# A change to a kernel

A Trainium2 kernel in raw Bass. Each change is traced through the code before it is run; then its result is given, and at the end why.

## The inputs

From the reference program:

~~~python
kernel_name = 'mk_gnn_preln_d4_gnn_r16_90c6fb'
~~~

The reference program's inputs, by name, type and shape:

~~~text
x: float32 [3125, 64]
src: int32 [100000]
dst: int32 [100000]
edge_attr_32: float32 [100000, 32]
edge_attr_64: float32 [100000, 64]
L0_gnn_Wq: float32 [3, 64, 64]
L0_gnn_bq: float32 [3, 64]
L0_gnn_Wk: float32 [3, 64, 64]
L0_gnn_bk: float32 [3, 64]
L0_gnn_Wv: float32 [3, 64, 64]
L0_gnn_bv: float32 [3, 64]
L0_gnn_We: float32 [3, 64, 64]
L0_gnn_Ws: float32 [3, 64, 64]
L0_gnn_bs: float32 [3, 64]
L0_gnn_ln_gamma: float32 [2, 64]
L0_gnn_ln_beta: float32 [2, 64]
L2_gnn_weight: float32 [96, 64]
L2_gnn_bias: float32 [64]
L3_gnn_W: float32 [64, 64]
L3_gnn_attn_l: float32 [64]
L3_gnn_attn_r: float32 [64]
L3_gnn_bias: float32 [64]
~~~

## The kernel

This version passes the check below. Parts that the changes do not touch are left out, as marked.

~~~python
import concourse.bass as bass
from concourse import mybir
from contextlib import ExitStack, contextmanager
N, E, D, D32, L = 3125, 100000, 64, 32, 3
P = 128
NB = (N + P - 1) // P
NP = NB * P
BT = 2
NG = -(-E // (BT * P))
T = NG + NB - 1
WIN_BATCHES = [45] * 8 + [30, 15, 10]
NC = 784
EP = NC * P
G4 = 2
NG4 = NC // G4
WIN = 16
NW4 = NP // WIN
NQ = 5
Q4 = -(-(NG4 + NW4) // NQ)
T4 = NQ * Q4
# ... lines 21 to 27 stand in the diff
WIN_N = [BT * n for n in WIN_BATCHES]
NWIN = len(WIN_BATCHES)
WMAX = max(WIN_N)
QN = -(-P // BT) * BT
R_SLOTS = 110
RBAT = R_SLOTS // BT
RW = 162
XO = D32 + D
# ... lines 36 to 42 stand in the diff
BIG = 1e30
assert sum(ADJ_N) == T4 and NBAT == T and NB % 5 == 0 and WIN_T0[8] == 8 * WMAX
f32, i32, u16, bf16 = mybir.dt.float32, mybir.dt.int32, mybir.dt.uint16, mybir.dt.bfloat16
ALU = mybir.AluOpType
ACT = mybir.ActivationFunctionType
AX = mybir.AxisListType
ET = mybir.EngineType
class Steps:
    def __init__(self, eng, sem):
        self.eng, self.sem, self.base, self.n = eng, sem, 0, 0
    def link(self, ins):
        ins.then_inc(self.sem, 1)
        self.n += 1
        self.eng.wait_ge(self.sem, self.base + self.n)
    def enter(self, i, per):
        self.start, self.per = self.n, per
        self.base, self.n = i * per + self.start, 0
    def leave_body(self):
        assert self.n == self.per, (self.n, self.per)
    def leave(self, trips):
        self.base, self.n = 0, self.start + trips * self.per
@contextmanager
def phase(nc, names):
    with ExitStack() as c:
        sems = {n: c.enter_context(nc.semaphore(n)) for n in names.split()}
        with nc.Block() as block:
            yield block, sems
        nums = sorted(s.num for s in sems.values())
        at = [k for k in range(len(nums)) if not k or nums[k] != nums[k - 1] + 1] + [len(nums)]
# ... lines 72 to 81 stand in the diff
    light, last = 196, NBAT - 4
    weigh = lambda k: 36 * min(k, light) + 100 * max(0, k - light) if l < 2 else k
    return share_weighed(ADJ_N[l], weigh(min(j, last)), weigh(min(j + 1, last)), weigh(last))
def share_weighed(n, a, b, of):
    return range(n * a // of, n * b // of)
class Words:
    def __init__(self, at, end):
        self.at, self.end = at, end
    def take(self, n):
        o = self.at
        self.at += n
        assert self.at <= self.end, (self.at, self.end)
        return o
def build(nc, a, out):
    x_d, src_d, dst_d, at_d = a["x"], a["src"], a["dst"], a["attr"]
    xt_t = nc.dram_tensor("node_table", (NP, D), f32).ap()
    xl_t = nc.dram_tensor("last_node_table", (NP, D + 2), f32).ap()
    res_t = nc.dram_tensor("residual", (NP, D), f32).ap()
    row_t = nc.dram_tensor("slot_rows", (ROWS, P), bf16).ap()
    at_v = at_d.rearrange("(g q p) f -> g p q f", q=BT, p=P)
    blk = lambda t: t.rearrange("(b p) f -> p b f", p=P)
    ctx = ExitStack()
    with ctx:
        sb = lambda n, s, d: ctx.enter_context(nc.sbuf_tensor(n, s, d))
        LOW, HIGH = NB * NP // 2, 8400
        arena = sb("arena", [P, LOW + HIGH], f32)
# ... lines 108 to 112 left out
        identz = sb("identz", [P, 2 * P], bf16)
        identb = identz[:, 0:P]
        stage = sb("stage", [P, 2000], f32)
        adj_t = nc.dram_tensor("edge_counts", (P, NB * NP), bf16).ap()
# ... lines 117 to 120 left out
        def V(off, *shape, dt=f32, parts=P):
            n = 1
            for s in shape:
                n *= s
            words = n if dt in (f32, i32) else (n + 1) // 2
            v = arena[0:parts, off:off + words]
            if dt != f32:
                v = v.bitcast(dt)
            if n % 2 and dt not in (f32, i32):
                v = v[:, 0:n]
            if len(shape) == 2:
                v = v.rearrange("p (a b) -> p a b", b=shape[1])
            if len(shape) == 3:
                v = v.rearrange("p (a b c) -> p a b c", b=shape[1], c=shape[2])
            return v
        def A(off, *shape, dt=f32, parts=P):
            return V(LOW + off, *shape, dt=dt, parts=parts)
# ... lines 138 to 140 left out
        KEY4 = V(high.take(T4 * G4), T4, G4)
        LO4 = V(high.take(T4 * G4 // 2), T4, G4, dt=u16)
        iota1 = V(high.take(IW // 2), IW, dt=u16)
        w4 = high.take(T4)
        w4row = V(w4, T4, dt=i32, parts=1)
        flag_row = arena[32:33, w4:w4 + T4].bitcast(i32)
# ... lines 147 to 156 left out
        CFD = V(rows4, ROWS, parts=1)
        crow, brow = [arena[32 * q:32 * q + 1, rows4:rows4 + T].bitcast(i32) for q in (1, 2)]
        CBD = V(mem.take(ROWS // 2 + 1), ROWS + ROWS % 2, dt=bf16, parts=1)
        LKS = V(mem.take(ROWS // 2 + 1), ROWS + 2 - ROWS % 2, dt=bf16, parts=1)
# ... lines 161 to 169 left out
        layer_mem = mem.at
        bc = lambda v, n=D: v.unsqueeze(2).to_broadcast([v.shape[0], v.shape[1], n])
# ... lines 172 to 178 left out
        def norm_dve(dve, st, s, X, Y, call=1, tmp=A(5200, NB, D), stat=A(3225 + 1920, 2, NB)):
# ... lines 180 to 183 left out
            st.link(dve.tensor_tensor(tmp, Y, Y, ALU.mult))
            st.link(dve.tensor_reduce(ST2, tmp, AX.X, ALU.add))
# ... lines 186 to 192 left out
        tmp = Words(layer_mem, LOW + 3225)
        with phase(nc, "qp ldd ldx ldw lds cst cio cnt gi ms p1 p2 p3 p4 c1 c2 c3 c4 mm mc st var std h row tr key ktr kc wr") as (block, s):
            FD = V(tmp.take(NG), NG, dt=i32)
            F4 = V(tmp.take(NG4), NG4, dt=i32)
            FS = V(tmp.take(NG), NG)
            FS4 = V(tmp.take(NG4), NG4)
            CIO = V(tmp.take(max(NG, NG4)), max(NG, NG4))
            JK = V(tmp.take(NG), NG)
            QROW = V(tmp.take(QN), QN, parts=1)
            QP = V(tmp.take(1), 1)
            SLI = V(tmp.take(NC), NC, dt=i32)
            TC, TC4 = V(tmp.take(NWIN), NWIN), V(tmp.take(NQ), NQ)
            CNT, CNT4 = V(tmp.take(NWIN), NWIN), V(tmp.take(NQ), NQ)
            GI, GI4 = V(tmp.take(NWIN), NWIN, dt=i32), V(tmp.take(NQ), NQ, dt=i32)
            LO, LOW4 = V(tmp.take(NWIN), NWIN), V(tmp.take(NQ), NQ)
            TB = V(tmp.take(NWIN), NWIN)
            DG = V(tmp.take(NWIN * P), NWIN, P, dt=i32)
            SG = V(tmp.take(NWIN * P), NWIN, P, dt=i32)
            DF = V(tmp.take(NWIN * P), NWIN, P)
            DZ = V(tmp.take(NWIN * P), NWIN, P)
            SF = V(tmp.take(NWIN * P), NWIN, P)
            DB = V(tmp.take(NWIN * P // 2), NWIN, P, dt=bf16)
            D4 = V(tmp.take(NQ * G4 * P), NQ, G4 * P, dt=i32)
            S4 = V(tmp.take(NQ * G4 * P), NQ, G4 * P, dt=i32)
            H4 = V(tmp.take(NQ * G4 * P), NQ, G4 * P, dt=i32)
            r4, k4 = tmp.take(max(NQ * G4 * P, NB * D)), tmp.take(max(NQ * G4 * P, NB * D))
            R4, K4 = V(r4, NQ, G4 * P), V(k4, NQ, G4 * P)
            X0, XT = V(r4, NB, D), V(k4, NB, D)
            FR, LR = V(tmp.take(ROWS), ROWS, parts=1), V(tmp.take(ROWS), ROWS, parts=1)
            WH = V(tmp.take(ROWS), ROWS, parts=1)
# ... lines 223 to 228 stand in the diff
            @block.sync
            def _(sp):
                sp.dma_start(FD, a["first_dst"].rearrange("(o n) -> o n", o=1).to_broadcast([P, NG])).then_inc(s["ldd"], 16)
                sp.dma_start(F4, a["first_dst4"].rearrange("(o n) -> o n", o=1).to_broadcast([P, NG4])).then_inc(s["ldd"], 16)
                sp.dma_start(X0, blk(x_d)).then_inc(s["ldx"], 16)
                sp.dma_start(SRT, a["src_t"]).then_inc(s["lds"], 16)
                sp.dma_start(MQ[0:D], a["w_edge_key"]).then_inc(s["ldw"], 16)
                sp.dma_start(WQT[0:D], a["w_query_t"]).then_inc(s["ldw"], 16)
                for l in range(L):
                    sp.dma_start(WU[l][0:D + 1, AB:UW], a["w_skip"][l]).then_inc(s["ldw"], 16)
                sp.dma_start(WVE, a["w_edge_value"]).then_inc(s["ldw"], 16)
                sp.dma_start(BV, a["L0_gnn_bv"].rearrange("(o l) n -> o l n", o=1).to_broadcast([P, L, D])).then_inc(s["ldw"], 16)
                for q, n in ((0, "ln_gamma"), (1, "ln_beta")):
                    sp.dma_start(GB[:, :, q, :], a["L0_gnn_" + n].rearrange("(o l) n -> o l n", o=1).to_broadcast([P, L - 1, D]))\
                        .then_inc(s["ldw"], 16)
                sp.wait_ge(s["h"], 1)
                sp.dma_start(blk(xt_t), H[:, :, 0:D]).then_inc(s["wr"], 16)
                sp.wait_ge(s["c1"], 1)
                for to, fr in ((crow, CI), (brow, BI), (flag_row, FI)):
                    sp.dma_start(to, fr).then_inc(s["wr"], 16)
                sp.wait_ge(s["row"], 1)
                sp.dma_start(row_t[0:WIN_T0[8], :].rearrange("(w p) e -> p w e", w=8), DB[0:WMAX, 0:8]).then_inc(s["wr"], 16)
                for w in range(8, NWIN):
                    sp.dma_start(row_t[WIN_T0[w]:WIN_T0[w] + WIN_N[w], :], DB[0:WIN_N[w], w]).then_inc(s["wr"], 16)
                sp.wait_ge(s["ldw"], 16 * 9)
                sp.wait_ge(s["wr"], 16 * 8)
            @block.gpsimd
            def _(pool):
                def iota(out, pattern, base, cm):
                    return pool.iota(out, pattern=pattern, base=base, channel_multiplier=cm,
                                     allow_small_or_imprecise_dtypes=True)
                iota(CIO, [[1, max(NG, NG4)]], 0, 0).then_inc(s["cio"], 1)
                iota(TC[:, 0:8], [[WMAX, 8]], 0, 1).then_inc(s["cio"], 1)
                for w in range(8, NWIN):
                    iota(TC[:, w:w + 1], [[1, 1]], WIN_T0[w], 1).then_inc(s["cio"], 1)
                iota(TC4, [[Q4, NQ]], 0, 1).then_inc(s["cio"], 1)
                iota(QROW, [[0, QN // BT], [1, BT]], 0, 0).then_inc(s["cio"], 1)
                pool.memset(ONES, 1.0).then_inc(s["cio"], 1)
                pool.memset(DG, 0).then_inc(s["ms"], 1)
                pool.memset(SG, 0).then_inc(s["ms"], 1)
                pool.memset(D4, 0).then_inc(s["ms"], 1)
                pool.memset(S4, 0).then_inc(s["ms"], 1)
                pool.memset(identf[:, :], 0.0).then_inc(s["ms"], 1)
                pool.memset(identz[:, :], 0.0).then_inc(s["ms"], 1)
# ... lines 273 to 280 left out
                for fr, to in ((dst_d, DG), (src_d, SG)):
                    for w in range(NWIN):
                        pool.indirect_dma_start(
                            out=to[0:WIN_N[w], w], out_offset=None, in_=fr.rearrange("(g e) -> g e", e=P),
                            in_offset=bass.IndirectOffsetOnAxis(ap=GI[0:WIN_N[w], w:w + 1], axis=0)).then_inc(rec, 16)
                pool.wait_ge(s["gi"], 2)
                for fr, to in ((dst_d, D4), (src_d, S4)):
                    for w in range(NQ):
                        pool.indirect_dma_start(
                            out=to[0:Q4, w], out_offset=None, in_=fr.rearrange("(g e) -> g e", e=G4 * P),
                            in_offset=bass.IndirectOffsetOnAxis(ap=GI4[0:Q4, w:w + 1], axis=0)).then_inc(rec4, 16)
# ... lines 292 to 300 left out
            def _(pe):
# ... lines 302 to 320 left out
                        n, o = WIN_N[w], 1536 + 1024 * q + cols(w)
                        ins = pe.matmul(ps[0:1, o:o + n], DF[0:n, w, e:e + 1], identf[0:n, 0:n], start=True, stop=True)
                ins.then_inc(s["p2"], 1)
                pe.wait_ge(s["c1"], 1)
                pe.wait_ge(s["c3"], 1)
                for w in range(NWIN):
                    n = WIN_N[w]
                    pe.transpose(ps[:, cols(w):cols(w) + n], DZ[0:n, w], identf[0:n, 0:n])
                pe.matmul(ps[:, 1024:1024 + NWIN], ONES[0:1, :], DZ[0:1, :, 0], start=True, stop=True).then_inc(s["p3"], 1)
                pe.wait_ge(s["c4"], 1)
                for w in range(NWIN):
                    n = WIN_N[w]
                    ins = pe.transpose(ps[:, 1536 + cols(w):1536 + cols(w) + n], SF[0:n, w], identf[0:n, 0:n])
                ins.then_inc(s["p4"], 1)
                pe.wait_ge(s["key"], 1)
                for q, fr in enumerate((R4, K4)):
                    for w in range(NQ):
                        o = keys_at(q, w)
                        for j in range(G4):
                            ins = pe.transpose(ps[:, o + j * Q4:o + (j + 1) * Q4], fr[0:Q4, w, j * P:(j + 1) * P], identf[0:Q4, 0:Q4])
                        ins.then_inc(s["ktr"], 1)
# ... lines 342 to 347 stand in the diff
                st.link(dve.tensor_tensor(FS, FD, CIO[:, 0:NG], ALU.add))
                st.link(dve.tensor_scalar(FS, FS, float(BT), None, ALU.mult))
                for w in range(NWIN):
                    n = WIN_N[w]
                    st.link(dve.tensor_scalar(JK[0:n, 0:NG - 1], FS[0:n, 1:], TC[0:n, w:w + 1], 0.0, ALU.is_le, ALU.add,
                                              accum_out=CNT[0:n, w:w + 1]))
                dve.sem_inc(s["cnt"], 1)
                dve.wait_ge(s["qp"], 1)
                st.link(dve.tensor_copy(QP, ps[:, 1024:1025]))
                for w in range(NWIN):
                    n = WIN_N[w]
                    ins = dve.tensor_scalar(GI[0:n, w:w + 1], CNT[0:n, w:w + 1], float(BT), QP[0:n], ALU.mult, ALU.add)
                ins.then_inc(s["gi"], 1)
                st.link(dve.tensor_single_scalar(F4, F4, 4, ALU.logical_shift_right))
                st.link(dve.tensor_tensor(FS4, F4, CIO[:, 0:NG4], ALU.add))
                for w in range(NQ):
                    st.link(dve.tensor_scalar(JK[0:Q4, 0:NG4 - 1], FS4[0:Q4, 1:], TC4[0:Q4, w:w + 1], 0.0, ALU.is_le, ALU.add,
                                              accum_out=CNT4[0:Q4, w:w + 1]))
                dve.sem_inc(s["cnt"], 1)
                dve.tensor_copy(GI4[0:Q4], CNT4[0:Q4]).then_inc(s["gi"], 1)
                dve.wait_ge(s["ldx"], 16)
                dve.memset(H[:, :, D:D + 2], 1.0)
                norm_dve(dve, st, s, X0, H[:, :, 0:D], tmp=XT, stat=STAT)
# ... lines 371 to 374 left out
                st.link(dve.tensor_single_scalar(SRT, SRT, P - 1, ALU.bitwise_and))
                dve.tensor_copy(SHI, SLI)
                dve.tensor_copy(SLO, SRT)
                dve.memset(DEG, 0.0)
                for w in range(NWIN):
                    n = WIN_N[w]
                    ins = dve.tensor_scalar(TB[0:n, w:w + 1], TC[0:n, w:w + 1], QP[0:n], 1.0 / BT, ALU.subtract, ALU.mult)
                st.link(ins)
                for w in range(NWIN):
                    n = WIN_N[w]
                    ins = dve.tensor_tensor(LO[0:n, w:w + 1], TB[0:n, w:w + 1], CNT[0:n, w:w + 1], ALU.subtract)
                st.link(ins)
                for w in range(NWIN):
                    n = WIN_N[w]
                    ins = dve.tensor_scalar(LO[0:n, w:w + 1], LO[0:n, w:w + 1], float(P), -1.0, ALU.mult, ALU.add)
                st.link(ins)
                st.link(dve.tensor_tensor(LOW4[0:Q4], TC4[0:Q4], CNT4[0:Q4], ALU.subtract))
                st.link(dve.tensor_scalar(LOW4[0:Q4], LOW4[0:Q4], float(WIN), -1.0, ALU.mult, ALU.add))
                dve.wait_ge(s["p1"], 1)
                dve.wait_ge(s["mc"], 1)
                for k, o, n in ((0, 0, WIN_T0[5] // BT), (512, WIN_T0[5] // BT, T - WIN_T0[5] // BT)):
# ... lines 396 to 410 stand in the diff
                dve.sem_inc(s["c2"], 1)
                st.link(dve.memset(DZ, 0.0))
                for w in range(NWIN):
                    n = WIN_N[w]
                    ins = dve.tensor_scalar(DZ[0:n, w], DF[0:n, w], LO[0:n, w:w + 1], None, ALU.subtract)
                st.link(ins)
                st.link(dve.scalar_tensor_tensor(DZ, DZ, 0.5, DZ, ALU.is_gt, ALU.mult))
                st.link(dve.scalar_tensor_tensor(DZ, DZ, P + 0.5, DZ, ALU.is_lt, ALU.mult))
                dve.sem_inc(s["c3"], 1)
                st.link(dve.tensor_copy(DB, DZ))
                dve.sem_inc(s["row"], 1)
                st.link(dve.tensor_copy(SF, SG))
                dve.tensor_scalar(MK, DZ, 0.5, -BIG, ALU.is_lt, ALU.mult)
                dve.memset(SB[:, :, 0:1], 1.0)
                dve.memset(SB[:, :, P:P + 2], 1.0)
                dve.tensor_tensor(SB[:, :, 1:P], DF[:, :, 1:], DF[:, :, 0:P - 1], ALU.not_equal)
                for q, e in ((0, 0), (1, P - 1)):
                    ins = dve.tensor_tensor(KE[q], DF, bc(DF[:, :, e], P), ALU.not_equal)
                st.link(ins)
                sbke = V(SBKE, NWIN * (3 * P + 2), dt=bf16)
                st.link(dve.tensor_scalar(sbke, sbke, -BIG, None, ALU.mult))
                dve.wait_ge(s["p2"], 1)
                for k, o, n in ((0, 0, WIN_T0[5]), (512, WIN_T0[5], ROWS - WIN_T0[5])):
                    dve.tensor_copy(FR[:, o:o + n], ps[0:1, 1536 + k:1536 + k + n])
# ... lines 435 to 437 left out
                st.link(dve.tensor_tensor(WH, FR, LR, ALU.not_equal))
                st.link(dve.memset(LKS, 1.0))
                st.link(dve.tensor_tensor(LKS[:, 1:ROWS], FR[:, 1:], LR[:, 0:ROWS - 1], ALU.not_equal))
                st.link(dve.tensor_tensor(CFD, WH, LKS[:, 0:ROWS], ALU.add))
                st.link(dve.tensor_tensor(CBD[:, 0:ROWS], WH, LKS[:, 1:ROWS + 1], ALU.add))
# ... lines 443 to 459 left out
                st.link(dve.scalar_tensor_tensor(R4, R4, WIN + 0.5, R4, ALU.is_lt, ALU.mult))
                st.link(dve.tensor_single_scalar(H4, S4, 7, ALU.logical_shift_right))
                st.link(dve.scalar_tensor_tensor(K4, H4, float(WIN), R4, ALU.mult, ALU.add))
# ... lines 463 to 466 left out
                for q, to in enumerate((LO4, KEY4)):
                    for w in range(NQ):
                        dve.wait_ge(s["ktr"], (NQ * q + w) // 2 * 2 + 2)
                        o = keys_at(q, w)
                        dve.tensor_copy(to[:, w * Q4:(w + 1) * Q4].rearrange("p t j -> p j t"),
                                        ps[:, o:o + G4 * Q4].rearrange("p (j t) -> p j t", j=G4))
        def conv(l):
# ... lines 474 to 478 left out
            h_mem = Words(high.at, LOW + HIGH)
            RING = V(m.take(R_SLOTS * RW), R_SLOTS, RW)
            U = V(m.take(NB * AB), NB, AB)
            SK = V(m.take(NB * D), NB, D)
            AGG = V(m.take(NB * CW), NB, CW)
# ... lines 484 to 496 left out
            CFX = [V(m.take(WMAX + 1), WMAX + 1, parts=1) for _ in range(2)]
            CBX = V(m.take(WMAX + 1), WMAX + 1, parts=1)
            FG = [V(m.take(WMAX), WMAX, parts=1) for _ in range(2)]
            DL = V(m.take(2), 2, parts=1)
# ... lines 501 to 506 left out
            BI = V(m.take(5 * D), 5, D)
# ... lines 508 to 516 left out
            WPS = ps[:, 2048:2048 + NB * WIN]
            ACC = [al[:, 200 * k:200 * (k + 1)].bitcast(bf16) for k in range(2)]
            LOH = [al[:, 400 + P * k:400 + P * (k + 1)].bitcast(bf16).rearrange("p (a b) -> p a b", b=P) for k in range(3)]
            KOH = [[stage[:, 200 * (2 * k + q):200 * (2 * k + q + 1)].bitcast(bf16) for q in range(2)] for k in range(3)]
            ACC.append(stage[:, 1200:1400].bitcast(bf16))
# ... lines 522 to 533 left out
            names += " ah am acp kst nd skb at atc no yd hn xst deg root var std"
            with phase(nc, names) as (block, s):
                eld = [s[f"eld{k}"] for k in range(LEAD)]
                rwl = [s[f"rwl{k}"] for k in range(2)]
                def slot_free(eng, j):
                    if j >= RBAT:
                        eng.wait_ge(s["bmm"], j - RBAT + 1)
                @block.gpsimd
                def _(pool):
                    st = Steps(pool, s["pst"])
                    for j in range(NBAT):
                        slot_free(pool, j)
                        for t in range(BT * j, BT * j + BT):
                            pool.indirect_dma_start(
                                out=RING[:, t % R_SLOTS, XO:XO + XG], out_offset=None, in_=table[:, :],
                                in_offset=bass.IndirectOffsetOnAxis(ap=IDX[:, t:t + 1], axis=0)).then_inc(got[j % LEAD], 16)
                    pool.wait_ge(s["nd"], 1)
                    pool.wait_ge(s["uc"], 5)
                    for i in range(5):
                        b = slice(5 * i, 5 * i + 5)
                        st.link(pool.tensor_tensor(BI, bc(IND[:, b]), BV[:, l:l + 1, :].to_broadcast([P, 5, D]), ALU.mult))
                        st.link(pool.tensor_tensor(SK[:, b], SK[:, b], BI, ALU.add))
                        pool.sem_inc(s["skb"], 1)
# ... lines 557 to 567 stand in the diff
                        for i in range(5):
                            sp.wait_ge(s["hn"], i + 1)
                            sp.dma_start(blk(to)[:, 5 * i:5 * i + 5], H[:, 5 * i:5 * i + 5, 0:n]).then_inc(s["xst"], 16)
                        sp.wait_ge(s["xst"], 80)
                @block.scalar
                def _(act):
                    st = Steps(act, s["ast"])
                    for r in range(2):
                        act.dma_start(ROWB[r], row_t[5 * BT * r:5 * BT * (r + 1), :].rearrange("(o t) e -> o (t e)", o=1)
                                      .to_broadcast([P, 5 * BT * P])).then_inc(rwl[r], 16)
                    for i in range(5):
                        act.wait_ge(s["ht"], i + 1)
                        if i >= 2:
                            act.wait_ge(s["up"], i - 1)
                        act.activation(HT[i % 2][0:D + 1, :], ps[0:D + 1, 3072:3712], ACT.Copy).then_inc(s["hc"], 1)
                    def load_rows(r):
                        act.dma_start(ROWB[r % 2], row_t[5 * BT * r:5 * BT * (r + 1), :].rearrange("(o t) e -> o (t e)", o=1)
                                      .to_broadcast([P, 5 * BT * P])).then_inc(rwl[r % 2], 16)
                    def one_hot_rows(j):
                        r = j // 5
                        act.wait_ge(rwl[r % 2], 16 * (r // 2 + 1))
                        if j >= 6:
                            act.wait_ge(s["pu"], j - 5)
                        o = OHT[j % 6]
                        act.activation(o, ROWB[r % 2][:, (j % 5) * BT * P:(j % 5 + 1) * BT * P], ACT.Square, bias=pid1, scale=-1.0)\
                            .then_inc(s["sq"], 1)
                        act.wait_ge(s["sq"], j + 1)
                        act.activation(o, o, ACT.Relu, bias=1.0, scale=-1.0).then_inc(s["oht"], 1)
                        if j % 5 == 4 and r + 2 < NBAT // 5:
                            load_rows(r + 2)
                    def copy_counts(k):
                        act.wait_ge(s["am"], k + 1)
                        if k >= 3:
                            act.wait_ge(s["kst"], 16 * (k - 2))
# ... lines 602 to 614 stand in the diff
                    for w in range(NWIN):
                        for ja, jb in steps(w):
                            for j in ja:
                                for k in adjacency_slots(l, j - 3) if j >= 3 else ():
                                    store_counts(k)
                                if j + 4 < NBAT:
                                    one_hot_rows(j + 4)
                                for k in adjacency_slots(l, j - 2) if j >= 2 else ():
                                    copy_counts(k)
                        n = WIN_N[w]
                        if w:
                            act.wait_ge(s["shifted"], w + 1)
                            act.activation(RS, EPS_, ACT.Exp, scale=OH0[:, w:w + 1]).then_inc(s["rescale"], 1)
                        act.wait_ge(s["shifted"], w + 1)
                        act.activation(EX[0:n], EX[0:n], ACT.Exp).then_inc(s["expd"], 1)
                        act.wait_ge(s["pturned"], w + 1)
                        act.activation(PT[w % 2][:, 0:n], TPS[:, 0:n], ACT.Copy).then_inc(s["weights"], 1)
                    act.wait_ge(s["kst"], 16 * adjn)
                    if l == 1:
                        act.wait_ge(s["deg"], 1)
                        act.activation(DIS[:, :], DIS[:, :], ACT.Sqrt).then_inc(s["root"], 1)
                    for i in range(5):
                        act.wait_ge(s["at"], i + 1)
# ... lines 638 to 645 left out
                def _(pe):
# ... lines 647 to 661 left out
                    def expand(j, b):
# ... lines 663 to 665 left out
                        for q in range(BT):
                            ins = pe.matmul(UPS[j % 2][:, q * AB:(q + 1) * AB], OHT[j % 6][:, q * P:(q + 1) * P],
                                            U[:, bass.ds(b, 1), :].rearrange("p a b -> p (a b)"), start=True, stop=True)
                        ins.then_inc(s["pu"], 1)
                    def aggregate(j):
                        pe.wait_ge(s["woh"], j + 1)
                        if j >= 2:
                            pe.wait_ge(s["add"], j - 1 + window_of(j - 2))
                        r = (BT * j) % R_SLOTS
                        for q in range(BT):
                            ins = pe.matmul(BPS[j % 2][:, 0:AB], WOH[j % 2][:, q], RING[:, r + q, D32:D32 + AB],
                                            start=q == 0, stop=q == BT - 1)
                        if last:
                            for q in range(BT):
                                ins = pe.matmul(BPS[j % 2][:, AB:CW], WOD[j % 2][:, q], RING[:, r + q, 0:D32],
                                                start=q == 0, stop=q == BT - 1)
                        ins.then_inc(s["bmm"], 1)
                    def count_sources(j):
                        pe.wait_ge(s["oh"], j + 1)
                        for q in range(2):
                            ins = pe.matmul(DPS, OHL[j % 2][:, q], OHH[j % 2][:, q, 0:NB], start=j == 0 and q == 0,
                                            stop=j == HIST - 1 and q == 1)
                        ins.then_inc(s["hm"], 1)
# ... lines 689 to 709 stand in the diff
                            for j in ja:
                                if j + 1 < NBAT:
                                    expand(j + 1, block_of(j + 1))
                            for j in jb:
                                aggregate(j)
                            for j in ja:
                                if hist and j < HIST:
                                    count_sources(j)
                                for k in adjacency_slots(l, j - 1) if j else ():
                                    window_counts(k)
                        if w == NWIN:
                            break
                        n = WIN_N[w]
                        pe.wait_ge(s["pr"], sum(WIN_BATCHES[:w + 1]))
                        pe.transpose(LPS[0:n, :], AL[w % 2][:, 0:n], identf[:, :]).then_inc(s["turned"], 1)
                        pe.wait_ge(s["scanned"], w + 1)
                        pe.matmul(RPS[:, 0, 0:n], FW[0:n, P - 1:P], identf[0:n, 0:n], start=True, stop=True)
                        pe.matmul(RPS[:, 1, 0:n], MX[0:n, 0:1], identf[0:n, 0:n], start=True, stop=True).then_inc(s["ends"], 1)
                        pe.wait_ge(s["chained"], w + 1)
                        if w:
# ... lines 730 to 735 left out
                    def turn(i):
# ... lines 737 to 741 left out
                        ins.then_inc(s["at"], 1)
# ... lines 743 to 756 left out
                def _(dve):
                    st = Steps(dve, s["st"])
                    dve.memset(AGG, 0.0)
                    if l == 0:
                        dve.memset(RING[:, :, XO + D:XO + D + 1], 1.0)
# ... lines 762 to 772 left out
                    def product(j):
# ... lines 774 to 779 left out
                        for q in range(BT):
                            c = BT * j + q - WIN_T0[w]
                            ins = dve.tensor_tensor_reduce(out=PR[j % 3][:, q], in0=UPS[j % 2][:, q * AB:(q + 1) * AB],
                                                           in1=RING[:, r + q, D32:D32 + AB], scale=1.0, scalar=0.0,
# ... lines 784 to 792 left out
                    def key_hots(k):
# ... lines 794 to 796 left out
                        for q in range(G4):
                            ins = dve.tensor_scalar(KOH[k % 3][q], iota1[:, 0:NB * WIN], KEY4[:, adj0 + k, q:q + 1], None, ALU.is_equal)
                        ins.then_inc(s["ah"], 1)
                    def weighted(j, q):
# ... lines 801 to 808 left out
                        if last:
                            ins = dve.tensor_scalar(WOD[j % 2][:, q], iota1[:, 0:P], DZT[:, t:t + 1],
                                                    RING[:, t % R_SLOTS, RW - 1:RW], ALU.is_equal, ALU.mult)
                        if q == BT - 1:
                            ins.then_inc(s["woh"], 1)
                    def add(j, b):
                        dve.wait_ge(s["bmm"], j + 1)
                        dve.wait_ge(s["add"], j + window_of(j))
                        to = AGG[:, bass.ds(b, 1), :].rearrange("p a b -> p (a b)")
                        dve.tensor_tensor(to, to, BPS[j % 2], ALU.add).then_inc(s["add"], 1)
                    def softmax(w, b):
# ... lines 820 to 830 left out
                        dve.tensor_tensor_scan(out=cf[:, 1:n + 1], data0=CFD[:, t0:t0 + n], data1=RPS[:, 0, 0:n],
                                               initial=cf[:, 0:1], op0=ALU.add, op1=ALU.max)
                        st.link(dve.tensor_tensor_scan(out=CBX[:, 0:n][:, ::-1], data0=CBD[:, t0:t0 + n][:, ::-1],
                                                       data1=RPS[:, 1, 0:n][:, ::-1], initial=-BIG, op0=ALU.add, op1=ALU.max))
                        if w:
                            st.link(dve.tensor_tensor(DL[:, 1:2], CBX[:, 0:1], LKS[:, t0:t0 + 1], ALU.add))
                            st.link(dve.tensor_tensor(DL[:, 0:1], cf[:, 0:1], DL[:, 1:2], ALU.subtract))
                            st.link(dve.tensor_scalar(DL[:, 0:1], DL[:, 0:1], 0.0, None, ALU.min))
                        dve.tensor_copy(nxt[:, 0:1], cf[:, n:n + 1])
                        dve.tensor_tensor(FG[0][:, 0:n], cf[:, 0:n], LKS[:, t0:t0 + n], ALU.add)
                        dve.tensor_tensor(FG[1][:, 0:n], CBX[:, 1:n + 1], LKS[:, t0 + 1:t0 + n + 1], ALU.add).then_inc(s["chained"], 1)
                        dve.wait_ge(s["spread"], w + 1)
                        st.link(dve.tensor_copy(FC[0:n], CPS[0:n]))
                        for q in range(2):
                            st.link(dve.scalar_tensor_tensor(MX[0:n], KE[q][0:n, w], FC[0:n, q:q + 1], MX[0:n], ALU.add, ALU.max))
                        dve.tensor_tensor(EX[0:n], LG[0:n], MX[0:n], ALU.subtract).then_inc(s["shifted"], 1)
                        if w:
                            dve.wait_ge(s["rescale"], w)
                            dve.wait_ge(s["add"], sum(WIN_BATCHES[:w]) + w - 1)
                            to = AGG[:, bass.ds(b, 1), 0:AB].rearrange("p a b -> p (a b)")
                            dve.tensor_scalar(to, to, RS, None, ALU.mult).then_inc(s["add"], 1)
# ... lines 852 to 859 stand in the diff
                        for ja, jb in steps(w):
                            for j in jb:
                                for q in range(BT):
                                    weighted(j, q)
                                    if q == 0 and j - 2 >= first(w - 1):
                                        add(j - 2, block_of(j - 2))
                            for j in ja:
                                product(j)
                                if hist and j < HIST:
                                    sources(j)
                                for k in adjacency_slots(l, j):
                                    key_hots(k)
                        if w:
                            for k in range(first(w) - 2, first(w)):
                                add(k, block_of(k))
                        if w < NWIN:
                            softmax(w, block_of(first(w)))
                    dve.wait_ge(s["add"], T + NWIN - 1)
                    st.link(dve.tensor_scalar(RD, AGG[:, :, 2 * D], 0.5, None, ALU.max))
                    dve.tensor_scalar(IND, AGG[:, :, 2 * D], 0.5, None, ALU.is_gt).then_inc(s["nd"], 1)
# ... lines 880 to 932 left out
        CW_ = 5
        NCK = NW4 // CW_
        CKE = CW_ * NB * WIN
# ... lines 936 to 938 left out
        def chunk(k):
            from_ = STG[k % NST].rearrange("p (w s j) -> p s w j", s=NB, j=WIN)
            to = adj3[:, :, k * CW_ * WIN:(k + 1) * CW_ * WIN].rearrange("p s (w j) -> p s w j", j=WIN)
            return to, from_
        ONEB = al[:, 330:331].bitcast(bf16)[:, 0:1]
        with phase(nc, "cl0 cl1 cl2 cl3 cl4 cr0 cr1 cr2 cr3 cr4 one ld st ex exd ln lnd xr wr var std") as (block, s):
            landed, laid = [s[f"cl{k}"] for k in range(NST)], [s[f"cr{k}"] for k in range(NST)]
            @block.sync
            def _(sp):
                sp.dma_start(X, blk(x_d)).then_inc(s["ld"], 16)
                for k in range(NCK):
                    if k >= NST:
                        sp.wait_ge(laid[k % NST], k // NST)
                    sp.dma_start(STG[k % NST], adj_t[:, k * CKE:(k + 1) * CKE]).then_inc(landed[k % NST], 16)
                residual_store(sp, s)
            @block.scalar
            def _(act):
                def lay(k):
                    to, from_ = chunk(k)
                    act.wait_ge(landed[k % NST], 16 * (k // NST + 1))
                    act.activation(to, from_, ACT.Copy).then_inc(laid[k % NST], 1)
# ... lines 960 to 972 left out
            def _(pool):
                for k in range(NCK):
                    if ENGS[k % NST] == "pool":
                        to, from_ = chunk(k)
                        pool.wait_ge(landed[k % NST], 16 * (k // NST + 1))
                        pool.tensor_copy(to, from_).then_inc(laid[k % NST], 1)
            @block.tensor
            def _(pe):
                pe.wait_ge(s["one"], 1)
                k = 0
                for d in range(NB):
                    while k < NCK and k * CW_ * WIN < (d + 1) * P:
# ... lines 985 to 989 left out
            def _(dve):
                def lay(k):
                    to, from_ = chunk(k)
                    dve.wait_ge(landed[k % NST], 16 * (k // NST + 1))
                    dve.tensor_copy(to, from_).then_inc(laid[k % NST], 1)
                mine = [k for k in range(NCK) if ENGS[k % NST] == "dve"]
                st = Steps(dve, s["st"])
# ... lines 997 to 1045 left out
        def split3(dve, st, v, to):
            st.link(dve.tensor_copy(to[:, :, 0], v))
            st.link(dve.tensor_tensor(TM5, v, to[:, :, 0], ALU.subtract))
            st.link(dve.tensor_copy(to[:, :, 1], TM5))
            return dve.tensor_tensor(to[:, :, 2], TM5, to[:, :, 1], ALU.subtract)
        def spread_pe(pe, g3, d0, o, ready=None):
            for q in range(5):
                if ready:
                    ready(q)
                for c in range(5):
                    for sx in range(5 * q, 5 * q + 5):
                        last = pe.matmul(ps[:, o + 256 * c:o + 256 * c + 3 * D], adj3[:, sx, bass.ds((d0 + c) * P, P)],
# ... lines 1058 to 1180 left out
                st = Steps(dve, s["st"])
# ... lines 1182 to 1266 left out
        FB = N // P
# ... lines 1268 to 1285 left out
        with phase(nc, "lim lims limb sel mn1 st mn t1 dg t2 xr ex mx mu mm oc bl b3 wr oh ot") as (block, s):
            @block.sync
            def _(sp):
                sp.dma_start(B3, a["L3_gnn_bias"].rearrange("(o n) -> o n", o=1).to_broadcast([P, D])).then_inc(s["bl"], 16)
                for i in range(NCH):
                    sp.wait_ge(s["oc"], i + 1)
                    full = min(5 * i + 5, FB)
                    sp.dma_start(out[5 * i * P:full * P, :].rearrange("(b p) f -> p b f", p=P), XS[:, 5 * i:full]).then_inc(s["wr"], 16)
# ... lines 1294 to 1363 left out
                st = Steps(dve, s["st"])
# ... lines 1365 to 1453 left out
_PAD = {"x": (NP, 0), "src": (EP, NP - 1), "dst": (EP, NP - 1), "edge_attr_32": (NG * BT * P, 0), "edge_attr_64": (NG * BT * P, 0)}
def kernel(**inputs):
# ... lines 1456 to 1460 left out
    for name, (rows, fill) in _PAD.items():
        w = np.full((rows,) + host[name].shape[1:], fill, host[name].dtype)
        w[:host[name].shape[0]] = host[name]
# ... lines 1464 to 1467 left out
    lay["first_dst"] = host["dst"][:NG * BT * P:BT * P]
    lay["first_dst4"] = host["dst"][::G4 * P]
    lay["src_t"] = host["src"].reshape(NC, P).T
# ... lines 1471 to 1475 left out
    for name, v in lay.items():
        arrays["in_" + name] = v = np.ascontiguousarray(v)
        args[name] = nc.dram_tensor("in_" + name, v.shape, mybir.dt.from_np(v.dtype), kind="ExternalInput").ap()
# ... lines 1479 to 1482 left out
~~~

## The check

Each version is built for the chip and then run in the instruction-level simulator with its race detector on. The run must end, and the outputs must be finite and agree with the reference within bounds. A version can fail by a data race, a semaphore race, a deadlock, NaN or inf, wrong values, a read of memory that it has not written, or a refusal by the build. The simulator fills memory that was never written with NaN and refuses most reads of bytes that still belong to an earlier tile.

## Change 1, to the kernel above

~~~diff
--- before.py
+++ after.py
@@ -21,7 +21,8 @@
 IW = 640
 ADJ_N = [245, 245, 105]
 ADJ_AT = [sum(ADJ_N[:k]) for k in range(3)]
-ADJ_ROW = 17
+ADJ_ROW, ADJ_WIN = 17, 3
+NWW = -(-T4 // ADJ_WIN)
 NBAT = sum(WIN_BATCHES)
 ROWS = NBAT * BT
 WIN_T0 = [BT * sum(WIN_BATCHES[:w]) for w in range(len(WIN_BATCHES))]
@@ -36,7 +37,8 @@
 AB = 2 * D + 1
 UW = AB + D
 LEAD = RBAT
-REGS = 5
+REGS = 4
+NREG = -(-T // REGS)
 HIST = NC // 4
 STEPS, TELE = 10, 0.1
 EPS = 1e-5
@@ -72,10 +74,13 @@
         for k in range(len(at) - 1):
             nc.gpsimd.sem_clear(range(nums[at[k]], nums[at[k + 1] - 1] + 1))
         nc.all_engine_barrier()
-def row_values(nc, eng, row, at, n, top):
+def word_value(nc, eng, row, at):
     return nc.values_load_multi_w_load_instructions(
-        row[0:1, at:at + n], engines=[eng], min_val=0, max_val=top,
-        skip_runtime_bounds_check_because="the rows hold chunks, blocks and windows of slots, which are in range for any edges")[1]
+        row[0:1, at:at + 1], engines=[eng], min_val=0, max_val=(1 << 24) - 1,
+        skip_runtime_bounds_check_because="the words hold fields of 24 bits together")[1][0]
+def field(nc, word, at, bits, top):
+    v = (word >> at) & ((1 << bits) - 1) if at else word & ((1 << bits) - 1)
+    return nc.s_assert_within(v, 0, top, skip_runtime_bounds_check_because="the fields hold groups, blocks and windows of slots, in range for any edges")
 def share(n, k, of):
     return range(n * k // of, n * (k + 1) // of)
 def adjacency_slots(l, j):
@@ -223,6 +228,7 @@
             TR = V(tmp.take(IW), IW, parts=1)
             CI, BI, FI = [V(tmp.take(n), n, dt=i32, parts=1) for n in (T, T, T4)]
             SRT = V(tmp.take(NC), NC, dt=i32)
+            PK = V(tmp.take(NWW * ADJ_WIN), NWW * ADJ_WIN, parts=1)
             MQ = V(tmp.take(L * AB), L, AB)
             WQT = V(tmp.take(L * (D + 1)), L, D + 1)
             STAT = V(tmp.take(2 * NB), 2, NB)
@@ -342,6 +348,20 @@
             @block.vector
             def _(dve):
                 st = Steps(dve, s["st"])
+                def pack(to, values, per, bits):
+                    n = values.shape[1]
+                    full, words = n // per, -(-n // per)
+                    part = PK[:, 0:words]
+                    if words > full:
+                        st.link(dve.memset(part, 0.0))
+                    for k in range(per):
+                        v = values[:, k::per]
+                        if k:
+                            st.link(dve.scalar_tensor_tensor(part[:, 0:v.shape[1]], v, float(1 << bits * k), part[:, 0:v.shape[1]],
+                                                             ALU.mult, ALU.add))
+                        else:
+                            st.link(dve.tensor_copy(part[:, 0:v.shape[1]], v))
+                    st.link(dve.tensor_copy(to[:, 0:words], part))
                 dve.wait_ge(s["ldd"], 32)
                 dve.wait_ge(s["cio"], 8)
                 st.link(dve.tensor_single_scalar(FD, FD, 7, ALU.logical_shift_right))
@@ -396,15 +416,16 @@
                     dve.tensor_copy(CI[:, o:o + n], ps[0:1, k:k + n * BT:BT])
                     ins = dve.scalar_tensor_tensor(WH[:, o:o + n], TR[:, o:o + n], -1.0, ps[0:1, k:k + n * BT:BT], ALU.add, ALU.subtract)
                 st.link(ins)
-                st.link(dve.tensor_scalar(BI, WH[:, 0:T], float(NB - 1), None, ALU.min))
+                st.link(dve.tensor_scalar(WH[:, 0:T], WH[:, 0:T], float(NB - 1), None, ALU.min))
+                pack(BI, WH[:, 0:T], REGS, 5)
                 for k, o, n in ((cols4(0), 0, 4 * Q4), (cols4(4), 4 * Q4, Q4)):
                     ins = dve.scalar_tensor_tensor(WH[:, o:o + n], TR[:, o:o + n], -1.0, ps[0:1, k:k + n], ALU.add, ALU.subtract)
                 st.link(ins)
                 st.link(dve.tensor_scalar(WH[:, 0:T4], WH[:, 0:T4], float(NW4 - 1), None, ALU.min))
-                st.link(dve.tensor_scalar(w4row, WH[:, 0:T4], float(NB * WIN), None, ALU.mult))
+                pack(w4row, WH[:, 0:T4], ADJ_WIN, 8)
                 st.link(dve.memset(FR[:, 0:1], 1.0))
                 st.link(dve.tensor_tensor(FR[:, 1:T4], WH[:, 1:T4], WH[:, 0:T4 - 1], ALU.not_equal))
-                st.link(dve.tensor_scalar(FI, FR[:, 0:T4], float(P), None, ALU.mult))
+                pack(FI, FR[:, 0:T4], ADJ_ROW, 1)
                 dve.sem_inc(s["c1"], 1)
                 dve.wait_ge(rec, 16 * 2 * NWIN)
                 st.link(dve.tensor_copy(DF, DG))
@@ -557,11 +578,11 @@
                 @block.sync
                 def _(sp):
                     for j in range(NBAT):
-                        if j % REGS == 0:
-                            gs = row_values(nc, ET.SP, crow, j, REGS, NG - 1)
+                        g = nc.s_assert_within(word_value(nc, ET.SP, crow, j), 0, NG - 1,
+                                               skip_runtime_bounds_check_because="the row holds groups of slots, in range for any edges")
                         slot_free(sp, j)
                         r = (BT * j) % R_SLOTS
-                        sp.dma_start(RING[:, r:r + BT, 0:XO], at_v[bass.ds(gs[j % REGS], 1), :, :, :].rearrange("o p q f -> (o p) q f"))\
+                        sp.dma_start(RING[:, r:r + BT, 0:XO], at_v[bass.ds(g, 1), :, :, :].rearrange("o p q f -> (o p) q f"))\
                             .then_inc(eld[j % LEAD], 16)
                     if not last:
                         to, n = (xl_t, D + 2) if l == 1 else (xt_t, D)
@@ -602,13 +623,12 @@
                         act.activation(ACC[(adj0 + k) % 3], WPS, ACT.Copy).then_inc(s["acp"], 1)
                     def store_counts(k):
                         t = adj0 + k
-                        if k == 0 or t % ADJ_ROW == 0:
-                            wins[0] = row_values(nc, ET.Activation, w4row, t, ADJ_ROW - t % ADJ_ROW, (NW4 - 1) * NB * WIN)
-                            wins[1] = t
+                        if k == 0 or t % ADJ_WIN == 0:
+                            wins[0] = word_value(nc, ET.Activation, w4row, t // ADJ_WIN)
                         act.wait_ge(s["acp"], k + 1)
                         if k:
                             act.wait_ge(s["kst"], 16 * k)
-                        act.dma_start(adj_t[:, bass.ds(wins[0][t - wins[1]], NB * WIN)], ACC[t % 3]).then_inc(s["kst"], 16)
+                        act.dma_start(adj_t[:, bass.ds(field(nc, wins[0], 8 * (t % ADJ_WIN), 8, NW4 - 1) * (NB * WIN), NB * WIN)], ACC[t % 3]).then_inc(s["kst"], 16)
                     wins = {}
                     for j in range(4):
                         one_hot_rows(j)
@@ -689,21 +709,20 @@
                     def window_counts(k):
                         t = adj0 + k
                         if k == 0 or t % ADJ_ROW == 0:
-                            flags[0] = row_values(nc, ET.PE, flag_row, t, ADJ_ROW - t % ADJ_ROW, P)
-                            flags[1] = t
+                            flags[0] = word_value(nc, ET.PE, flag_row, t // ADJ_ROW)
                         pe.wait_ge(s["ah"], k + 1)
                         if k:
                             pe.wait_ge(s["acp"], k)
                         for q in range(G4):
                             ins = pe.matmul(WPS, LOH[k % 3][:, q], KOH[k % 3][q], start=q == 0, stop=t == 0 and q == G4 - 1)
                         if t:
-                            ins = pe.matmul(WPS, identz[:, bass.ds(flags[0][t - flags[1]], P)], ACC[(t - 1) % 3], start=False, stop=True)
+                            ins = pe.matmul(WPS, identz[:, bass.ds(field(nc, flags[0], t % ADJ_ROW, 1, 1) * P, P)], ACC[(t - 1) % 3], start=False, stop=True)
                         ins.then_inc(s["am"], 1)
                     regs, flags = {}, {}
                     def block_of(j):
                         if j % REGS == 0:
-                            regs[0] = row_values(nc, ET.PE, brow, j, REGS, NB - 1)
-                        return regs[0][j % REGS]
+                            regs[0] = word_value(nc, ET.PE, brow, j // REGS)
+                        return field(nc, regs[0], 5 * (j % REGS), 5, NB - 1)
                     expand(0, block_of(0))
                     for w in range(NWIN + 1):
                         for ja, jb in steps(w):
@@ -852,8 +871,8 @@
                     regs = {}
                     def block_of(j):
                         if j % REGS == 0 or not regs:
-                            regs[0] = row_values(nc, ET.DVE, brow, j, REGS, NB - 1)
-                        return regs[0][j % REGS]
+                            regs[0] = word_value(nc, ET.DVE, brow, j // REGS)
+                        return field(nc, regs[0], 5 * (j % REGS), 5, NB - 1)
                     def first(w):
                         return sum(WIN_BATCHES[:w])
                     for w in range(NWIN + 1):
~~~

### Trace

1. The hunks in order.
 - Constants: `ADJ_WIN = 3`, `NWW`, `REGS = 4`, `NREG`.
 - Helpers: `row_values` becomes `word_value` (one word) plus `field` (shift and mask).
 - Setup buffers: new `PK`, of `NWW * ADJ_WIN` words.
 - Setup vector block: new `pack`. `BI`, `w4row` and `FI` now hold packed words.
 - Sync: one `crow` word per batch.
 - Scalar: `w4row` word `t // 3`, with the field multiplied by 400.
 - Tensor: `flag_row` word `t // 17`, `brow` word `j // 4`.
 - Vector: `brow` word `j // 4`.
 - No semaphore, PSUM bank or DMA count changes.

2. Sizes. NB = 25, NP = 3200, NG = ceil(100000/256) = 391, T = 391 + 24 = 415, and the windows give 360 + 55 = 415 batches. NG4 = 392, NW4 = 200, Q4 = ceil(592/5) = 119, T4 = 595, and 245 + 245 + 105 = 595. NWW = ceil(595/3) = 199, so `PK` has 597 words. The largest use is 199 words, which fits.

3. Space. `PK` adds 597 words (about 2.3 KiB) to `tmp`, which ends at `LOW + 3225` = 43225. `layer_mem` comes from lines left out, so no total can be formed. `Words.take` would assert on overflow, and `MQ`, `WQT` and `STAT` merely move. Nothing printed shows a shortage.

4. Does packing stay exact? VectorE computes in fp32, exact only below 2^24. Blocks: 4 fields of 5 bits, 20 bits, value at most 24. Windows: 3 fields of 8 bits, at most 199·65536 + 199·256 + 199, below 2^24. Flags: 17 bits. `float(1 << bits * k)` parses as 1 << (bits·k), so the scalars are 32, 1024, 32768, then 256, 65536, then up to 2^16. Each partial sum is exact, and the final copy to int32 loses nothing.

5. Strides and tails. `pack(BI, WH[:, 0:T], 4, 5)`: full = 103, words = 104, so the memset runs. `values[:, k::4]` has 104, 104, 104, 103 elements. `pack(w4row, ..., 3, 8)`: 199 words, slices of 199, 198, 198. `pack(FI, ..., 17, 1)`: exactly 35 words, no memset, and k = 0 writes all 35 before any add reads them. Every `part` element is written before its read.

6. Ordering inside `pack`. The Trainium skill warns that the Vector engine's pipeline flush does not make a same-engine read after write safe. Every instruction here goes through `st.link`, which increments and then waits, including the in-place `part` updates and the in-place min on `WH`. The next writes to `WH` come after `pack` has drained, and the next `pack` overwrites `PK` only after the last copy to `to` has completed. `dve.sem_inc(s["c1"], 1)` follows the final link.

7. Who fills the words before they are read? `w4row` is written directly on partition 0. `brow` and `flag_row` are filled by sync DMAs after `c1`, and sync waits `s["wr"]` for 16 · 8: one table store, three rows, one joint row store, three window stores, which is 8. The phase then ends with a barrier. Counts are unchanged.

8. Suspicion: `for to, fr in ((crow, CI), (brow, BI), (flag_row, FI))` still copies all of `BI` (415 words, 104 written) and all of `FI` (595 words, 35 written). The tails may be memory never written. This is a real read of such bytes unless something earlier filled that part of the arena. What follows from it? Both sides are int32 views, so the fill is moved as raw bits with no arithmetic and no cast. The copies land in `brow[104:]` and `flag_row[35:]`. The highest indices read later are 414 // 4 = 103 and 594 // 17 = 34, so no consumer touches the tails. Whether the check objects to a bare integer copy of filler is not decided by a printed line. It stays as the chief residual risk.

9. Block words on TensorE. `expand(0, block_of(0))` loads word 0, and calls then rise by one: j = 4 loads word 1, a middle j = 208 loads word 52, and j = 412 loads word 103, whose fields 0, 1, 2 serve 412 to 414. The cached word always covers the asked j.

10. Block words on VectorE. Here window starts matter, since the old REGS of 5 divided all of them. `softmax(w, block_of(first(w)))` comes after `add(k, block_of(k))` for first(w) − 2 and first(w) − 1. At w = 1, first = 45: `block_of(44)` loaded word 11 (44 to 47), so 45 takes field 1. The next window's adds start again at 45, 46, 47, then 48 reloads. At 90, word 22 was loaded at 88. At 135, word 33 was loaded at 132. At 180, a reload happens both times. At 405, word 101 was loaded at 404. No call steps back across a word, so the unaligned starts are harmless.

11. Window words on ScalarE. Layer 0 starts with t = 0, word 0. Layer 1, k = 0: t = 245, word 81, field 2 at bit 16, then t = 246 reloads word 82. Layer 2: t = 490, word 163, field 1. Last: t = 594, word 198, field 0. The offset is at most 199·400 = 79600, plus 400 = 80000 = NB·NP, the end of the row of `adj_t`.

12. Flags on TensorE. The field is 0 or 1, times P, as before: offset 0 selects the first half of `identz`, offset 128 its second, ending at 256. Layer 1 begins at t = 245, word 14, field 7, and reloads at 255. Layer 2 begins at t = 490, word 28, field 14. `FR[0]` = 1 as before. At t = 0 no flag is used.

13. Sync. `word_value(nc, ET.SP, crow, j)` reads `CI`, which is unpacked, at j up to 414 of 415, before `slot_free` and the same DMA. The value is at most 390. The waits and increments are intact.

14. Register expressions. One word is held instead of up to 17 values, so held registers fall, while `field` adds temporaries. Python precedence gives `(word >> at) & mask`. The Trainium skill says that bass expressions are lowered to register operations, without naming shifts or masks, and nothing printed forbids them.

15. Weighing. Values, indices, reload points and orderings agree with the old meaning on every trip followed. The riskiest new access is the copy of the unwritten tails of `BI` and `FI`. Its effect is closed by `word_value(nc, ET.PE, brow, j // REGS)` and `t // ADJ_ROW`, which stop at 103 and 34. The forecast is a pass, with an unwritten-memory refusal as the next possibility and a builder refusal of the field expressions behind it.

Verdict before the run: it passes the check (chance of passing: 80 in 100).

### Result

The version read memory that it had not written, or went out of bounds.

~~~text
RuntimeError: Attempt to read data for sbuf tensor arena (id: 6) accessed memory that's partially uninitialized
~~~

## Trying a fix

Step 8 found this fault. The arena bytes that the message calls partially uninitialized are words 104 to 414 of `BI` and 35 to 594 of `FI`, read by the two sync copies. A repair must copy only the packed words; filling unused tails would serve no reader.

~~~diff
--- before.py
+++ after.py
@@ -251,5 +251,6 @@
                 sp.dma_start(blk(xt_t), H[:, :, 0:D]).then_inc(s["wr"], 16)
                 sp.wait_ge(s["c1"], 1)
-                for to, fr in ((crow, CI), (brow, BI), (flag_row, FI)):
+                for to, fr in ((crow, CI), (brow[:, 0:NREG], BI[:, 0:NREG]),
+                               (flag_row[:, 0:T4 // ADJ_ROW], FI[:, 0:T4 // ADJ_ROW])):
                     sp.dma_start(to, fr).then_inc(s["wr"], 16)
                 sp.wait_ge(s["row"], 1)
~~~

`pack` writes exactly `NREG` = 104 words of `BI` and 595 // 17 = 35 words of `FI`, and the narrowed copies read just those. Later reads stop at words 103 and 34. There are still three copies, so the wait for 16 * 8 on `wr` holds, and no space is added. The remaining risk is a fault in the field expressions or in left-out lines that the early stop hid; a pass is likely. Chance of passing: 88 in 100.

The patched version passed the check.

The run confirms that the narrowed copies read written words alone; the patched version was not run on a chip. The patch cures the fault and gives up nothing: packing, the three copies and the order stay. "A repair must copy only the packed words" is too strong, since writing the tails before `c1` would also end the unwritten read. The message names `arena`, not both views; the copy from `BI`, first in order, is the likely one.

## Why change 1 failed

The rule is the stated check: a version fails by "a read of memory that it has not written". Before the change the same copies were protected by the `tensor_scalar` writes, which filled all of `BI` and all of `FI`.

By the code only the checker objects: the copy moves int32 words unchanged, and no later load reaches a copied tail. No chip run is shown.

The trace in hindsight. Step 8 reached the exact place and then let it go. It called the tails "a real read of such bytes", then asked whether any consumer uses the copied tails, and held that the check's view of a bare copy was "not decided by a printed line".

The check's own text decides it, with no exemption for a raw move or an unused result. The DMA is itself the reader.

Step 15 repeated the error. It offered the `word_value` indices as the closing line, but those bound the reads of `brow` and `flag_row`, not of `BI` and `FI`.

A second sign was printed: change 1 defines `NREG = -(-T // REGS)`, and no changed line uses it. The patched version uses it as the extent of the `BI` copy. The field widths of step 4, the eight `wr` transfers of step 7 and the reload points of steps 9 to 12 hold.

To carry over. When a change packs a buffer into fewer words, compare the extent of every copy out of it with the extent now written. A DMA that reads an unwritten tail fails a check for unwritten memory even if nothing uses the copied tail.
